# A change to a kernel

A Trainium2 kernel in Tile for eight cores. Each change is traced through the code before it is run; then its result is given, and at the end why.

## The inputs

From the reference program:

~~~python
kernel_name = 'mk_xattn_ffn_d1_seqx_r2_c568e7'
~~~

The reference program's inputs, by name, type and shape, before any split over the cores:

~~~text
x: bfloat16 [8, 512, 512]
ctx_1024: bfloat16 [8, 512, 512]
L0_xattn_Wq: bfloat16 [512, 512]
L0_xattn_bq: bfloat16 [512]
L0_xattn_Wk: bfloat16 [512, 512]
L0_xattn_bk: bfloat16 [512]
L0_xattn_Wv: bfloat16 [512, 512]
L0_xattn_bv: bfloat16 [512]
L0_xattn_Wo: bfloat16 [512, 512]
L0_xattn_bo: bfloat16 [512]
L0_ffn_w_gate: bfloat16 [1536, 512]
L0_ffn_w_up: bfloat16 [1536, 512]
L0_ffn_w_down: bfloat16 [512, 1536]
~~~

## The kernel

This version passes the check below. Parts that the changes do not touch are left out, as marked.

~~~python
import numpy as np
import concourse.bass as bass
from concourse import mybir, bass_isa
from concourse.libnrt import PhysicalAddress, get_dma_mask_from_physical, logical_to_physical_core_id
F32 = mybir.dt.float32
BF = mybir.dt.bfloat16
# ... lines 7 to 12 stand in the diff
ALL = [list(range(8))]
ROWS = ("core_a", "core_b", "hbm")
S, E, NH, D = 512, 512, 16, 32
def input_shard_spec():
    return {
        "x": (ROWS, None, None),
        "ctx_1024": (ROWS, None, None),
        "L0_ffn_w_gate": (ROWS, None),
# ... lines 21 to 23 left out
def _tables():
# ... lines 25 to 27 left out
    emb = np.concatenate([f, f], axis=-1)
    cos = np.tile(np.cos(emb).T, (4, 1))
    sin = np.tile(np.sin(emb).T, (4, 1))
    ident = np.eye(128)
# ... lines 32 to 38 left out
    for e in range(128):
        sel[e, 0, e // 32] = sel[e, 1, 4 + e // 32] = 1.0
    pairs = np.zeros((128, 32))
    for h in range(8):
        pairs[h, h % 4 // 2] = 1.0
    return np.concatenate([ident, rot, sel.reshape(128, 16), pairs, cos, sin], axis=1).astype(ml_dtypes.bfloat16)
class Plan:
    def __init__(self):
# ... lines 47 to 55 stand in the diff
            seen.add(name)
            fn(e)
        assert len(seen) == len(self.tasks)
ORDER = """
n1:V n0:V n3:V bp:T g0:V g3:V g1:V n2:V sd0:A ri0:V g2:V xn0:V sd1:A xn1:V fx0:T et:A
ri1:V bpe:V fx1:T fe0:V Pk0:T fe1:V xn2:V xn3:V fx2:T Qk0:A fx3:T fe2:V fe3:V Sk0:V Pq0:T T1k0:V
T2k0:V Rk0:T Qq0:A Ak0:V T2q0:V Sq0:V Rq0:T T1q0:V N0:T Aq0:V Pq1:T NT0:V MB201:T NU0:V Qq1:A MA00:T
H0:T V3:T da0:V T2q1:G HE0:V Sq1:V XB201:A da1:V V0:T VE3:V XA00:A LB201:G da2:V MB200:T VE0:A Rq1:T
da3:V LA00:G MB101:T XB200:A ea1:V Pk1:T ds:V T1q1:G XB101:A ea0:V MB100:T dq1:G Aq1:V Fo1:T Qk1:A Fo3:T
MA01:T es:V dq3:G Eo1:A V2:T Eo3:V XA01:A T2k1:V dq0:G T1k1:V Rk1:T XB100:A Sk1:V dq2:G Fo0:T Ak1:V
N1:T VE2:A LA01:G dc:V MA10:T MB110:T Eo0:A NT1:V dm2:G Pk2:T NU1:V dm3:G H1:T Pq2:T Qk2:A HE1:V
dm0:G XA10:A T1k2:V Fo2:T dm1:G T2k2:V V1:T XB110:A Eo2:V Sk2:V eq0:G w10:T Qq2:A VE1:V LB200:G w11:T
w1e0:A MB111:T T1q2:V eq1:G Sq2:V Rk2:T w1e1:A MA11:T T2q2:V N2:T LA10:G Ak2:V XB111:A Rq2:T ec:V Pk3:T
NT2:V em2b:G XA11:A em1b:G Aq2:V em0b:G em3a:G AM00:T Qk3:A NU2:V MB210:T em3b:G DN00:V MA21:T em0a:G DR00:V
XB210:A H2:T AD00:V Pq3:T LA11:G HE2:V T1k3:V XA21:A Sk3:V em2a:G AM10:T T2k3:V em1a:G MB121:T Qq3:A DN10:V
LA21:G DR10:V w2:T XB121:A AD10:V MB120:T T1q3:G w2e:V AT00:T Rk3:T Sq3:V XB120:A AT10:T AE00:V MA20:T slab:G
AE10:V N3:T LB210:G Ak3:V XA20:A MB211:T NT3:V AM01:T XB211:A LA20:G T2q3:V MB220:T DN01:V NU3:V Rq3:T DR01:V
XB220:A LB211:G H3:T MB221:T AD01:V HE3:V Aq3:V AT01:T XB221:A AM20:T LB220:G AE01:V MA30:T DN20:V AM11:T DR20:V
LB221:G XA30:A AD20:V AT20:T DN11:V MA31:T DR11:V LA30:G AE20:V MB130:T XA31:A AD11:V O1s:T AT11:T XB130:A LA31:G
MB230:T AE11:V O10:T O11:T XB230:A O12:T AM30:T MB131:T DN30:V LB230:G DR30:V MB231:T XB131:A AD30:V AM21:T AT30:T
XB231:A O0s:T DN21:V AE30:V DR21:V O00:T AD21:V O01:T LB231:G root:A O13:T AT21:T O02:T B1:V O03:T AM31:T
# ... lines 77 to 82 stand in the diff
    V, A, G, T = nc.vector, nc.scalar, nc.gpsimd, nc.tensor
    out = outs[0]
    pid = nc.partition_id()
    table = nc.inline_tensor(_tables(), "xattn_tables")
    with tc.sbuf_pool(name="keep", bufs=1) as keep:
        consts = keep.tile([128, 1328], BF, name="consts")
        ident = consts[:, 0:128]
        rot = consts[:, 128:256]
# ... lines 91 to 94 left out
        ones = keep.tile([128, 128], BF, name="ones")
        x1 = keep.tile([128, 4, 512], F32, name="x1")
        xn2T = [keep.tile([128, 512], BF, name=f"xqT{h}") for h in range(4)]
        wall = keep.tile([128, 8, 2304], BF, name="wall")
        w1all, w2all = wall[:, :, 0:1536], wall[:, :, 1536:2304]
        w1b = keep.tile([128, 4, 8, 128], BF, name="w1b")
        xn2 = keep.tile([128, 4, 512], BF, name="xn2")
        mx1 = keep.tile([128, 4], F32, name="mx1")
        def exchange(src, k, name):
            loc = keep.tile([128, 1], F32, name=f"loc_{name}")
            V.tensor_reduce(out=loc[:], in_=src, axis=AX.X, op=OP.max)
            got = keep.tile([128, 8], F32, name=f"got_{name}")
# ... lines 107 to 110 left out
            one = keep.tile([128, 1], F32, name=f"one_{name}")
            V.tensor_reduce(out=one[:], in_=got[:], axis=AX.X, op=OP.max)
            top = keep.tile([128, 1], F32, name=f"top_{name}")
            G.partition_all_reduce(top[:], one[:], 128, bass_isa.ReduceOp.max)
            return top
        def send_max(src, name):
            loc = keep.tile([128, 1], F32, name=f"loc_{name}")
            if src is not None:
                V.tensor_reduce(out=loc[:], in_=src, axis=AX.X, op=OP.max)
            got = keep.tile([128, 8], F32, name=f"got_{name}")
            return loc, got
        def send(loc, got, name):
            with tc.collective(replica_groups=ALL, shared_outs=[got[:]], sems=1, stream=name) as cc:
                (recv,) = cc.sems
                inc = cc.remote_dma_broadcast_einops(got[:], loc[:], remote_sem=recv, repeat="R p f -> S p (R f)")
                cc.wait_inc(recv, inc, acquire=[got[:]], expected_ns=1200)
        def receive(got, name):
            one = keep.tile([128, 1], F32, name=f"one_{name}")
            V.tensor_reduce(out=one[:], in_=got[:], axis=AX.X, op=OP.max)
            top = keep.tile([128, 1], F32, name=f"top_{name}")
            G.partition_all_reduce(top[:], one[:], 128, bass_isa.ReduceOp.max)
            return top
        def qscale(top, factor, name):
            sc = keep.tile([128, 1], F32, name=f"sc_{name}")
            if factor is None:
                V.tensor_scalar(out=sc[:], in0=top[:], scalar1=1.0 / 32767.0, scalar2=1e-12, op0=OP.mult, op1=OP.max)
            else:
                V.tensor_scalar(out=sc[:], in0=top[:], scalar1=factor[:, 0:1], scalar2=1.0 / 32767.0, op0=OP.mult, op1=OP.mult)
                V.tensor_scalar(out=sc[:], in0=sc[:], scalar1=1e-12, scalar2=None, op0=OP.max)
            inv = keep.tile([128, 1], F32, name=f"inv_{name}")
            V.reciprocal(out=inv[:], in_=sc[:])
            if factor is not None:
                V.tensor_scalar(out=inv[:], in0=inv[:], scalar1=factor[:, 0:1], scalar2=None, op0=OP.mult)
            return sc, inv
        with tc.sbuf_pool(name="att", bufs=1) as sb, tc.sbuf_pool(name="pw", bufs=3) as pw, tc.psum_pool(name="ps", bufs=2) as ps, tc.manual_schedule(engines={mybir.EngineType.PE, mybir.EngineType.DVE, mybir.EngineType.Activation, mybir.EngineType.Pool}):
# ... lines 146 to 151 left out
            G.memset(bo[:], 0.0)
# ... lines 153 to 161 left out
            for i, n in enumerate(("q", "k", "v")):
# ... lines 163 to 180 left out
            eps = keep.tile([128, 1], F32, name="eps")
            V.memset(eps[:], 1e-5)
            dummy = keep.tile([128, 1], F32, name="dummy")
            A.activation(dummy[:], eps[:], AF.Sqrt)
            bias = sb.tile([128, 3, 4], F32, name="bias")
            wm = ps.tile([128, 2, 512], F32, name="wm", tag="s")
# ... lines 187 to 189 left out
            def evac(eng, out, in_):
                if eng is A:
                    A.copy(out, in_)
# ... lines 193 to 196 left out
            def flip(src, b, name, tag="o"):
                tp = ps.tile([128, 4, 128], BF, name=f"tp_{name}{b}", tag=tag)
                for h in range(4):
                    T.transpose(tp[:, h, :], src[:, b, h * 128:(h + 1) * 128], ident)
                return tp
# ... lines 202 to 204 left out
            def project_v_mm(t):
                pv = ps.tile([128, 512], F32, name=f"pv{t}", tag="w")
# ... lines 207 to 209 left out
            def project_v_evac(t, eng):
                evac(eng, vv[:, t, :, 0:32], pvs[t][:].rearrange("p (h d) -> p h d", d=32))
# ... lines 212 to 215 left out
            def proj_mm(n, et):
                src, bi = srcs[n]
# ... lines 218 to 238 left out
            neg = sb.tile([8, 128], BF, name="neg")
            V.memset(neg[:], -1.04 * 0.5 / np.sqrt(D))
            sqs, bounds = {}, {}
            def square(n, et, eng):
                sq = pw.tile([128, 512], BF, name=f"sq{n}{et}", tag=f"sq{n}", bufs=1)
# ... lines 244 to 251 left out
            def norms_top(et):
                top = sb.tile([8, 1], F32, name=f"top{et}")
# ... lines 254 to 315 left out
            def attend_den(et, half):
                po = pos[et, half]
                dn = den[:, 2 * et + half].rearrange("p (a b) c -> p a b c", a=2)
# ... lines 319 to 335 left out
            def attend_bias(et, half, eng):
                dst, src = attT[:, et, 256 * half:256 * half + 256], pts[et, half][:].rearrange("p a b -> p (a b)")
# ... lines 338 to 400 left out
                be = sb.tile([128, 1], F32, name="be")
# ... lines 402 to 451 left out
            class Dequant:
                def __init__(self, raw, nb, name):
                    self.w, self.nb, self.name = raw.rearrange("p (b c) -> p b c", c=32), nb, name
                    self.am, self.sc, self.iv = (sb.tile([128, nb, 1], F32, name=f"{t}{name}") for t in ("am", "wsc", "wiv"))
                    self.qi = sb.tile([128, nb, 32], I16, name=f"wq{name}")
                    self.qf = sb.tile([128, nb, 32], BF, name=f"wf{name}")
                    self.dq = sb.tile([128, nb, 32], BF, name=f"dq{name}")
                    self.flat = self.dq[:].rearrange("p b c -> p (b c)")
                def amax(self, b0):
                    V.tensor_reduce(out=self.am[:, b0:b0 + 12].rearrange("p b c -> p (b c)"), in_=self.w[:, b0:b0 + 12], axis=AX.X, op=OP.max, apply_absolute_value=True)
                def scale(self):
                    V.tensor_scalar(out=self.sc[:], in0=self.am[:], scalar1=1.0 / 7.0, scalar2=1e-12, op0=OP.mult, op1=OP.max)
                    V.reciprocal(out=self.iv[:], in_=self.sc[:])
# ... lines 465 to 470 left out
            def gather_slab(dst, slab, name):
                with tc.collective(replica_groups=ALL, shared_outs=[dst[:]], sems=1, stream=name) as cc:
                    (recv,) = cc.sems
                    inc = cc.remote_dma_broadcast_einops(dst[:], slab[:], remote_sem=recv, repeat="R p f -> S p R f")
                    cc.wait_inc(recv, inc, acquire=[dst[:]])
            def slab1_T(hp):
                tp = ps.tile([128, 2, 3, 128], BF, name=f"tw{hp}", tag="o")
# ... lines 478 to 482 left out
            def slab2_T():
                tp = ps.tile([128, 12, 64], BF, name="tw2", tag="o")
# ... lines 485 to 490 left out
            sd = sb.tile([128, 4], F32, name="sd")
# ... lines 492 to 506 left out
            def flip_bias():
                bp = ps.tile([128, 12], BF, name="bp", tag="w")
                T.transpose(bp[:], braw[:], ident[0:12, 0:12])
                return bp
            warm_pe(11)
            plan = Plan()
            engs = {"T": T, "A": A, "V": V, "G": G}
            tiles = {}
            def do(fn, *args):
                return lambda e: fn(*args)
            def step(key, fn):
                def run(e):
                    tiles[key] = fn()
                return run
            def move(dst, key, view=None):
                def run(e):
                    src = tiles[key][:]
                    evac(engs[e], dst, src if view is None else src.rearrange(view[0], **view[1]))
                return run
            def add_norm():
                plan.add("bp", "T", step("bp", flip_bias))
                plan.add("bpe", "V", move(bias[:].rearrange("p a b -> p (a b)"), "bp"), deps=["bp"])
                for h in range(2):
# ... lines 530 to 532 left out
                    plan.add(f"sd{h}", "A", do(in_root, h), deps=[f"g{2 * h}", f"g{2 * h + 1}"])
                    plan.add(f"ri{h}", "V", do(in_rstd, h), deps=[f"sd{h}"])
                    for i in (2 * h, 2 * h + 1):
                        plan.add(f"xn{i}", "V", do(in_norm, i), deps=[f"ri{h}"])
                        plan.add(f"fx{i}", "T", step(f"fx{i}", lambda i=i: flip(xn, i, "x")), deps=[f"xn{i}"])
                        plan.add(f"fe{i}", "VA", move(xnT[:, :, 128 * i:128 * i + 128], f"fx{i}"), deps=[f"fx{i}"])
                plan.add("et", "A", do(exp_table), deps=["sd0", "sd1"])
            def add_proj(et):
                for n in ("k", "q"):
                    plan.add(f"P{n}{et}", "T", do(proj_mm, n, et), deps=[f"Rk{et - 1}", f"Rq{et - 1}"] if et else ["fe0", "fe1", "fe2", "fe3"] if n == "q" else [])
                    plan.add(f"Q{n}{et}", "A", do(proj_evac, n, et), deps=[f"P{n}{et}", "bpe"])
                    for w, (wn, tab) in enumerate((("t2", sin), ("t1", cos))):
                        plan.add(f"T{2 - w}{n}{et}", "VG", (lambda n, wn, tab: lambda e: rot_mul(n, et, wn, tab, engs[e]))(n, wn, tab), deps=[f"Q{n}{et}"])
                    plan.add(f"S{n}{et}", "VG", (lambda n: lambda e: square(n, et, engs[e]))(n), deps=[f"Q{n}{et}"] + ([f"N{et - 1}"] if et else []))
# ... lines 547 to 553 left out
            def add_scores(et):
                for piece, tm, ta in (("A", 0.31, 0.79), ("B1", 0.43, 1.0), ("B2", 0.31, 0.79)):
                    for pr in range(2):
                        m = f"M{piece}{et}{pr}"
                        plan.add(m, "T", do(scores_mm, et, piece, pr), deps=[f"Ak{et}", f"Aq{et}"])
                        x_ = f"X{piece}{et}{pr}"
                        plan.add(x_, "A", do(scores_exp, et, piece, pr), deps=[m, f"HE{et}", "et"])
                        if piece != "B1":
                            plan.add(f"L{piece}{et}{pr}", "G", do(causal_mask, et, piece, pr), deps=[x_])
            def add_attend(et, half):
# ... lines 564 to 570 left out
                plan.add(f"AE{k}", "VA", (lambda e: attend_bias(et, half, engs[e])), deps=[f"AT{k}"])
            def add_dequant():
                for c in range(4):
                    plan.add(f"da{c}", "V", do(d1.amax, 12 * c))
                plan.add("ds", "V", do(d1.scale), deps=[f"da{c}" for c in range(4)])
                for c in range(4):
                    plan.add(f"dq{c}", "G", do(d1.quant, 12 * c), deps=["ds"])
                plan.add("dc", "V", do(d1.clamp), deps=[f"dq{c}" for c in range(4)])
                for c in range(4):
                    plan.add(f"dm{c}", "G", do(d1.mul, 12 * c, 12 * c, 12), deps=["dc"])
                for c in range(2):
                    plan.add(f"ea{c}", "V", do(d2.amax, 12 * c))
                plan.add("es", "V", do(d2.scale), deps=["ea0", "ea1"])
                for c in range(2):
                    plan.add(f"eq{c}", "G", do(d2.quant, 12 * c), deps=["es"])
                plan.add("ec", "V", do(d2.clamp), deps=["eq0", "eq1"])
                for r in range(4):
                    plan.add(f"em{r}a", "G", do(d2.mul, 4 * r, 6 * r, 4), deps=["ec"])
                    plan.add(f"em{r}b", "G", do(d2.mul, 16 + 2 * r, 6 * r + 4, 2), deps=["ec"])
                for hp in range(2):
                    plan.add(f"w1{hp}", "T", step(f"w1{hp}", lambda hp=hp: slab1_T(hp)), deps=[f"dm{c}" for c in range(4)])
                    plan.add(f"w1e{hp}", "VA", move(slab1[:, hp * 768:hp * 768 + 768], f"w1{hp}", ("p a b c -> p (a b c)", {})), deps=[f"w1{hp}"])
                plan.add("w2", "T", step("w2", slab2_T), deps=[f"em{r}{c}" for r in range(4) for c in "ab"])
                plan.add("w2e", "VA", move(slab2, "w2", ("p a b -> p (a b)", {})), deps=["w2"])
                plan.add("slab", "G", do(gather_slab, wall, slab, "w"), deps=["w1e0", "w1e1", "w2e"])
            def add_out():
                for b in range(4):
                    plan.add(f"Fo{b}", "T", step(f"Fo{b}", lambda b=b: flip(wo, b, "wo")))
                    plan.add(f"Eo{b}", "AV", move(wT["o"][:, :, 128 * b:128 * b + 128], f"Fo{b}"), deps=[f"Fo{b}"])
                for half in range(2):
                    for sbk in range(2):
                        i = 2 * half + sbk
                        last = [f"A{n}3" for n in "kq"] + [f"VE{t}" for t in range(4)] + [f"AE2{half}"] if half == 0 else ["MB231", f"AE2{half}"]
                        plan.add(f"O{i}s", "T", do(out_acc, half, (), True, False, (sbk,)), deps=last)
# ... lines 605 to 608 left out
                exps = [f"X{p}{et}{pr}" for p in ("A", "B1", "B2") for et in range(4) for pr in range(2)]
                plan.add("root", "A", do(sqrt_table), deps=exps)
                for half in range(2):
# ... lines 612 to 614 left out
                    for i in (a_, b_):
                        plan.add(f"y{i}", "AV", (lambda i: lambda e: out_norm(i, engs[e]))(i), deps=[f"rr{half}"])
                        plan.add(f"z{i}", "V", do(out_max, i), deps=[f"y{i}"])
                        plan.add(f"k{i}", "AV", (lambda i: lambda e: keep_x1(i, engs[e]))(i), deps=[f"y{i}"])
                plan.add("far", "V", do(far_rows), deps=[f"AD{et}{h}" for et in range(4) for h in range(2)])
                plan.add("cnt", "T", step("cnt", count_far), deps=["far", "O33"])
                plan.add("flag", "V", lambda e: V.tensor_copy(out=flag[:], in_=tiles["cnt"][:]), deps=["cnt"])
            def add_v():
                for t in range(4):
                    plan.add(f"V{t}", "T", do(project_v_mm, t))
                    plan.add(f"VE{t}", "VA", (lambda t: lambda e: project_v_evac(t, engs[e]))(t), deps=[f"V{t}"])
# ... lines 626 to 628 left out
            add_proj(0)
            add_scores(0)
            add_v()
            for et in range(1, 4):
                add_proj(et)
                add_scores(et)
            for et in range(4):
                for half in range(2):
# ... lines 637 to 643 stand in the diff
            for par in range(2):
                src = w1all.rearrange("p (k two) (hg c) -> p k two hg c", two=2, c=192)[:, :, par, :, 128:192]
                G.tensor_copy(out=w1b[:, :, :, par * 64:par * 64 + 64], in_=src)
            with tc.If(nc.values_load(flag[0:1, 0:1], min_val=0, max_val=128) > 0):
                attention_with_max()
            top = exchange(mx1[:], 4, "x")
            pT = []
            for h in range(4):
                p = ps.tile([128, 512], BF, name=f"pT{h}", tag="w" if h % 2 else "o")
# ... lines 653 to 658 stand in the diff
                if h % 2 == 0:
                    V.tensor_scalar(out=qi[:], in0=pT[h][:], scalar1=ix[:, 0:1], scalar2=None, op0=OP.mult)
                    V.tensor_copy(out=xn2T[h][:], in_=qi[:])
# ... lines 662 to 679 stand in the diff
                o_ = h * 384 + off
# ... lines 681 to 697 stand in the diff
                        self.last = ap
# ... lines 699 to 910 stand in the diff
                    root = PhysicalAddress.from_phys(logical_to_physical_core_id(arm.logical - rank, arm.node_id_4, trn_type="TRN2"), node_id=arm.node_id_4)
                    if rank == 0:
                        cc.wait_entry_barrier(synchronizes=[t[:] for t in yall])
                        total = sum(bin(get_dma_mask_from_physical(logical_to_physical_core_id(arm.logical + r, arm.node_id_4, trn_type="TRN2"), root.phys)).count("1") for r in range(1, 8))
                        for i in range(4):
                            cc.wait_inc(cc.sems[i], total, acquire=[yall[i][:]], expected_ns=2000)
                    else:
                        mask = get_dma_mask_from_physical(arm.pa.phys, root.phys)
                        for i in range(4):
                            cc.remote_dma(yall[i][:, rank - 1, :], ys[i][:], remote_sem=cc.sems[i], pid=root.pnc, routing_id=root.rid, dma_engine_mask=mask)
            with tc.If(pid == 0):
                for i in range(4):
                    nc.sync.dma_start(out=out[1:8, i * 128:(i + 1) * 128, :].rearrange("r p f -> p r f"), in_=yall[i][:])
~~~

## The check

Each version is built for the chip and then run in the instruction-level simulator with its race detector on. The run must end, and the outputs must be finite and agree with the reference within bounds. A version can fail by a data race, a semaphore race, a deadlock, NaN or inf, wrong values, a read of memory that it has not written, or a refusal by the build. The simulator fills memory that was never written with NaN and refuses most reads of bytes that still belong to an earlier tile. Tile gives a tile its slot at its first write; tiles of one tag take their slots in the order in which the code first writes them, while other ready work may be reordered; a deadlock over slots is found when the kernel is built.

## Change 1, to the kernel above

~~~diff
--- before.py
+++ after.py
@@ -7,6 +7,7 @@
 F16 = mybir.dt.float16
 I16 = mybir.dt.int16
 U16 = mybir.dt.uint16
+I32 = mybir.dt.int32
 AF = mybir.ActivationFunctionType
 OP = mybir.AluOpType
 AX = mybir.AxisListType
@@ -47,9 +48,9 @@
         self.tasks = {}
     def add(self, name, engines, fn, deps=()):
         self.tasks[name] = (engines, fn, deps)
-    def emit(self):
+    def emit(self, order):
         seen = set()
-        for word in ORDER.split():
+        for word in order.split():
             name, e = word.split(":")
             engines, fn, deps = self.tasks[name]
             assert e in engines and name not in seen and all(d in seen for d in deps), word
@@ -77,6 +78,21 @@
 AE21:V B0:V O3s:T DN31:V C1:V C0:V DR31:V O30:T rs0:A AD31:V O31:T O32:T rr0:V AT31:T far:V y1:A
 O2s:T AE31:V O20:T y0:A O33:T z1:V O21:T O22:T k1:A B3:V O23:T k0:A cnt:T B2:V C3:V C2:V
 z0:V rs1:A rr1:V flag:V y2:V y3:A z2:V k3:A k2:A z3:V
+"""
+FFN_ORDER = """
+g0:T sx32k:V g1:T ag0:V cg0:A g2:T ag1:V gp0:V cg1:A g3:T ag2:V gp1:V cg2:A g4:T ag3:V gp2:V
+cg3:A g5:T ag4:V g6:T gp3:V cg4:A ag5:V u0:T ag6:V cg5:A gp4:V cg6:A lg:V gp5:V sdg:G u1:T
+au0:V ong:V gtop:V cu0:A tpg:G u2:T au1:V flg:V cu1:A ing:V sg:V u3:T ig:V sgu:V au2:V qg0:G
+sgk:V qg5:G tq:V cu2:A qg2:V qg4:V u4:T au3:V ts:A qg3:G si2:A tu:V qg1:G si4:A tf:V u5:T
+au4:V ta:G si0:A sq2:G u6:T low:V au5:V cu4:A sq0:G neg:V cu5:A au6:V sdh:G si1:A gm2:V lu:V
+onh:V gm0:V sq4:G cu6:A tph:G cu3:A gm4:V sdu:G flh:V sq1:V si3:A inh:V onu:V ih:V tpu:G gm1:V
+q32:G q30:A flu:V sq3:V inu:V s3u:V iu:V q31:G gm3:V si5:A qu1:V s3k:V qu0:V qu2:G pr1:V qu3:A
+pr0:V ab1:V sq5:G ab0:A pr2:V gm5:V q34:A q33:G om0:V om1:V qu4:G pr3:V ab2:A qu5:G hold:V pr4:V
+ab3:A om2:V q35:G ab4:A om3:V pr5:V om4:V wk0:T ab5:V wk1:T om5:V wk2:T lo:V sdo:G wk3:T wk4:T
+ono:V tpo:G wk5:T flo:V wk6:T ino:V s4:V i4:V wk7:T dq00:V dq01:A dq12:G dq22:V dc00:V dc22:V dc12:A
+dq10:G dm00:T dc01:V dq02:V dq30:G dq21:A dc10:V dc02:V dm01:T dq20:A dc21:V dq11:G dc30:V dq31:V dq32:A dc20:V
+dm02:T dc11:V dc31:A dc32:V dm10:T y0:V dm11:T dm12:T dm20:T y1:V dm21:T dm22:T dm30:T y2:V dm31:T dm32:T
+y3:V
 """
 def kernel(tc, ins, outs):
     nc = tc.nc
@@ -637,7 +653,7 @@
                     add_attend(et, half)
             add_dequant()
             add_out()
-            plan.emit()
+            plan.emit(ORDER)
             warm = keep.tile([128, 1], F32, name="warm")
             G.tensor_copy(out=warm[:], in_=slab[:, 0:1])
             G.partition_all_reduce(warm[:], warm[:], 128, bass_isa.ReduceOp.max)
@@ -653,6 +669,9 @@
                 for i in range(4):
                     T.transpose(p[:, i * 128:(i + 1) * 128], xn2[:, i, h * 128:(h + 1) * 128], ident)
                 pT.append(p)
+            idle = ps.tile([128, 512], F32, name="idle", tag="s")
+            for j in range(4):
+                T.matmul(idle[:], lhsT=xn2[:, 0, 0:128], rhs=xn2[:, 0, :], start=True, stop=True)
             sx, ix = qscale(top, None, "x")
             for h in range(4):
                 qi = sb.tile([128, 512], I16, name=f"xi{h}")
@@ -662,18 +681,28 @@
                 else:
                     A.activation(qi[:], pT[h][:], AF.Copy, scale=ix[:, 0:1])
                     V.tensor_copy(out=xn2T[h][:], in_=qi[:])
-        with tc.sbuf_pool(name="ffn", bufs=1) as sb, tc.sbuf_pool(name="ft", bufs=2) as ft, tc.psum_pool(name="pf", bufs=4) as pf, tc.manual_schedule(engines={mybir.EngineType.DVE, mybir.EngineType.Activation}):
+        with tc.sbuf_pool(name="ffn", bufs=1) as sb, tc.sbuf_pool(name="ft", bufs=3) as ft, tc.psum_pool(name="pf", bufs=4) as pf, tc.manual_schedule(engines={mybir.EngineType.PE, mybir.EngineType.DVE, mybir.EngineType.Activation, mybir.EngineType.Pool}):
             NP = 6
             yall = [sb.tile([128, 7, 512], BF, name=f"yall{i}") for i in range(4)]
             g_raw = sb.tile([128, 12, 512], BF, name="g_raw")
             u_raw = sb.tile([128, 12, 512], BF, name="u_raw")
-            o = sb.tile([128, 12, 512], BF, name="o")
-            mg = sb.tile([128, NP], F32, name="mg")
-            mu = sb.tile([128, NP + 1], F32, name="mu")
-            loc2 = sb.tile([128, 2], F32, name="loc2")
+            o = u_raw
+            ob = sb.tile([128, 4, 12, 128], BF, name="ob")
+            ys = [sb.tile([128, 512], BF, name=f"y{i}") for i in range(4)]
+            mg = sb.tile([128, 7], F32, name="mg")
+            mu = sb.tile([128, 7], F32, name="mu")
             pre = sb.tile([128, 1], F32, name="pre")
             V.memset(pre[:], 0.0)
             A.activation(pre[:], pre[:], AF.Sigmoid)
+            low = sb.tile([128, 1], I32, name="low")
+            tl = {}
+            def column(name, dt=F32):
+                return keep.tile([128, 1], dt, name=name)
+            cols = {n: column(n) for n in ("sx32k", "s32g", "rg", "ig", "sg", "sgu", "sgk", "tf", "gtop", "loc_h", "s32u", "ru", "iu", "s32h", "rh", "ih", "s3u", "s3k", "s32o", "ro", "i4", "s4", "m4", "top_g", "top_u", "top_h", "top_o", "one_g", "one_u", "one_h", "one_o", "loc_g", "loc_u", "loc_o")}
+            tq, ts, tu = column("tq", I16), column("ts", F16), column("tu", U16)
+            gots = {n: keep.tile([128, 8], F32, name=f"got_{n}") for n in "guho"}
+            def c_(n):
+                return cols[n][:, 0:1]
             def dpos(b):
                 return (b % 4) * 2 + b // 4 if b < 8 else (4 + b % 2) * 2 + (b - 8) // 2
             def lhs(off, b, h):
@@ -681,17 +710,29 @@
                 if b < 8:
                     return w1all[:, b, o_:o_ + 128]
                 return w1b[:, b - 8, 2 * h + off // 192, :]
-            def mms(off, pr, name):
-                p = pf.tile([128, 2, 512], F32, name=f"{name}{pr}", tag="p")
-                for c in range(2):
-                    for h in range(4):
-                        T.matmul(p[:, c, :], lhsT=lhs(off, 2 * pr + c, h), rhs=xn2T[h][:], start=(h == 0), stop=(h == 3))
-                return p
             def pair(t, pr):
                 return t[:, 2 * pr:2 * pr + 2, :]
+            def blocks(j):
+                return range(2 * j, 2 * j + 2) if j < 5 else range(j + 5, j + 6)
+            def mms(m, j):
+                bl = blocks(j)
+                p = pf.tile([128, len(bl), 512], F32, name=f"{m}{j}", tag="p")
+                for c, b in enumerate(bl):
+                    for h in range(4):
+                        T.matmul(p[:, c, :], lhsT=lhs(0 if m == "g" else 192, b, h), rhs=xn2T[h][:], start=(h == 0), stop=(h == 3))
+                tl[m, j] = p
+            def amax(m, j):
+                V.tensor_reduce(out=(mg if m == "g" else mu)[:, j:j + 1], in_=tl[m, j][:], axis=AX.XY, op=OP.max, apply_absolute_value=True)
+            def copy(m, j, eng):
+                bl = blocks(j)
+                dst = (g_raw if m == "g" else u_raw)[:, bl[0]:bl[-1] + 1, :]
+                if eng is V:
+                    V.tensor_copy(out=dst, in_=tl[m, j][:])
+                else:
+                    A.copy(dst, tl[m, j][:])
             class Running:
-                def __init__(self, name, op):
-                    self.op, self.last, self.n = op, None, 0
+                def __init__(self, name):
+                    self.last, self.n = None, 0
                     self.bufs = [sb.tile([128, 2, 512], BF, name=f"{name}{i}") for i in range(2)]
                 def add(self, ap):
                     if self.last is None:
@@ -699,212 +740,174 @@
                         return
                     nxt = self.bufs[self.n % 2][:]
                     self.n += 1
-                    V.tensor_tensor(out=nxt, in0=self.last, in1=ap, op=self.op)
+                    V.tensor_tensor(out=nxt, in0=self.last, in1=ap, op=OP.max)
                     self.last = nxt
                 def finish(self, out):
                     t = self.bufs[self.n % 2]
-                    V.tensor_tensor(out=t[:, 0, :], in0=self.last[:, 0, :], in1=self.last[:, 1, :], op=self.op)
-                    V.tensor_tensor(out=t[:, 1, 0:256], in0=t[:, 0, 0:256], in1=t[:, 0, 256:512], op=self.op)
-                    V.tensor_reduce(out=out, in_=t[:, 1, 0:256], axis=AX.X, op=self.op)
-            def scaled(t, name, s32, fac, top):
-                V.tensor_scalar(out=s32[:], in0=top, scalar1=fac, scalar2=32767e-12, op0=OP.mult, op1=OP.max)
-                V.reciprocal(out=t[:], in_=s32[:])
-            def column(name):
-                return keep.tile([128, 1], F32, name=name)
-            gpos = Running("gpos", OP.max)
+                    V.tensor_tensor(out=t[:, 0, :], in0=self.last[:, 0, :], in1=self.last[:, 1, :], op=OP.max)
+                    V.tensor_tensor(out=t[:, 1, 0:256], in0=t[:, 0, 0:256], in1=t[:, 0, 256:512], op=OP.max)
+                    V.tensor_reduce(out=out, in_=t[:, 1, 0:256], axis=AX.X, op=OP.max)
+            gpos, omax = Running("gpos"), Running("omax")
+            def scale(eng, out, in_, s):
+                if eng is A:
+                    A.activation(out, in_, AF.Copy, scale=s)
+                elif eng is G:
+                    G.tensor_scalar(out=out, in0=in_, scalar1=s, scalar2=1.0, op0=OP.mult, op1=OP.mult)
+                else:
+                    V.tensor_scalar(out=out, in0=in_, scalar1=s, scalar2=None, op0=OP.mult)
+            def times(out, in_, s, k=None):
+                if k is None:
+                    V.tensor_scalar(out=c_(out), in0=c_(in_), scalar1=s, scalar2=None, op0=OP.mult)
+                else:
+                    V.tensor_scalar(out=c_(out), in0=c_(in_), scalar1=s, scalar2=k, op0=OP.mult, op1=OP.mult)
+            def floor32(n, fac):
+                V.tensor_scalar(out=c_(f"s32{n}"), in0=c_(f"top_{n}"), scalar1=c_(fac), scalar2=32767e-12, op0=OP.mult, op1=OP.max)
+            def inverse(n):
+                V.reciprocal(out=c_(f"r{n}"), in_=c_(f"s32{n}"))
+            def top(n):
+                G.partition_all_reduce(cols[f"top_{n}"][:], cols[f"one_{n}"][:], 128, bass_isa.ReduceOp.max)
+            def one(n):
+                V.tensor_reduce(out=c_(f"one_{n}"), in_=gots[n][:], axis=AX.X, op=OP.max)
+            def gate_q(pr, eng):
+                tl["qg", pr] = ft.tile([128, 2, 512], I16, name=f"qg{pr}", tag="q", bufs=9)
+                scale(eng, tl["qg", pr][:], pair(g_raw, pr), c_("ig"))
+            def gate_sig(pr):
+                tl["sig", pr] = ft.tile([128, 2, 512], F16, name=f"sig{pr}", tag="sig")
+                A.activation(tl["sig", pr][:], tl["qg", pr][:], AF.Sigmoid, scale=c_("sg"))
+            def gate_sq(pr, eng):
+                tl["sq", pr] = ft.tile([128, 2, 512], U16, name=f"sq{pr}", tag="sq")
+                scale(eng, tl["sq", pr][:], tl["sig", pr][:], 65536.0)
+            def gate_mul(pr):
+                V.tensor_tensor(out=pair(g_raw, pr), in0=tl["qg", pr][:], in1=tl["sq", pr][:], op=OP.mult)
+            def top_q(e):
+                V.tensor_scalar(out=tq[:], in0=c_("gtop"), scalar1=c_("ig"), scalar2=None, op0=OP.mult)
+            def top_sig(e):
+                A.activation(ts[:], tq[:], AF.Sigmoid, scale=c_("sg"))
+            def top_sq(e):
+                V.tensor_scalar(out=tu[:], in0=ts[:], scalar1=65536.0, scalar2=None, op0=OP.mult)
+            def top_mul(e):
+                V.tensor_tensor(out=c_("tf"), in0=tq[:], in1=tu[:], op=OP.mult)
+            def top_all(e):
+                G.partition_all_reduce(cols["loc_h"][:], cols["tf"][:], 128, bass_isa.ReduceOp.max)
+            def top_low(e):
+                V.tensor_scalar(out=low[:], in0=c_("loc_h"), scalar1=c_("sgu"), scalar2=0.28, op0=OP.mult, op1=OP.is_lt)
+            def negative_side(e):
+                with tc.If(nc.values_load(low[0:1, 0:1], min_val=0, max_val=1) > 0):
+                    for pr in range(NP):
+                        sig = ft.tile([128, 2, 512], F16, name=f"nsig{pr}", tag="sig")
+                        sq = ft.tile([128, 2, 512], U16, name=f"nsq{pr}", tag="sq")
+                        A.activation(sig[:], tl["qg", pr][:], AF.Sigmoid, scale=c_("sg"))
+                        V.tensor_scalar(out=sq[:], in0=sig[:], scalar1=65536.0, scalar2=None, op0=OP.mult)
+                        pg = ft.tile([128, 2, 512], BF, name=f"npg{pr}", tag="ab", bufs=2)
+                        V.tensor_tensor(out=pg[:], in0=tl["qg", pr][:], in1=sq[:], op=OP.mult)
+                        V.tensor_reduce(out=c_("gtop"), in_=pg[:], axis=AX.XY, op=OP.min)
+                        V.scalar_tensor_tensor(out=c_("loc_h"), in0=c_("gtop"), scalar=-1.0, in1=c_("loc_h"), op0=OP.mult, op1=OP.max)
+            def up_q(pr, eng):
+                tl["qu", pr] = ft.tile([128, 2, 512], I16, name=f"qu{pr}", tag="q", bufs=9)
+                scale(eng, tl["qu", pr][:], pair(u_raw, pr), c_("iu"))
+            def gate_q3(pr, eng):
+                tl["q3", pr] = ft.tile([128, 2, 512], I16, name=f"q3{pr}", tag="q3")
+                scale(eng, tl["q3", pr][:], pair(g_raw, pr), c_("ih"))
+            def prod(pr):
+                V.tensor_tensor(out=pair(o, pr), in0=tl["q3", pr][:], in1=tl["qu", pr][:], op=OP.mult)
+            def prod_abs(pr, eng):
+                tl["ab", pr] = ft.tile([128, 2, 512], BF, name=f"ab{pr}", tag="ab", bufs=2)
+                if eng is A:
+                    A.activation(tl["ab", pr][:], pair(o, pr), AF.Abs)
+                else:
+                    V.tensor_scalar(out=tl["ab", pr][:].bitcast(U16), in0=pair(o, pr).bitcast(U16), scalar1=0x7FFF, scalar2=None, op0=OP.bitwise_and)
+            def awake(j):
+                if j == 0:
+                    tl["awake"] = pf.tile([128, 512], F32, name="awake", tag="p")
+                T.matmul(tl["awake"][:], lhsT=ident, rhs=o[:, 11, :], start=True, stop=True)
+            def down_q(i, t, eng):
+                tl["q4", i, t] = ft.tile([128, 4, 128], I16, name=f"q4{i}{t}", tag="q4", bufs=4)
+                scale(eng, tl["q4", i, t][:], o[:, 4 * t:4 * t + 4, i * 128:i * 128 + 128], c_("i4"))
+            def down_c(i, t, eng):
+                dst = ob[:, i, 4 * t:4 * t + 4]
+                if eng is A:
+                    A.copy(dst, tl["q4", i, t][:])
+                else:
+                    V.tensor_copy(out=dst, in_=tl["q4", i, t][:])
+            def down_mm(i, t):
+                if t == 0:
+                    tl["dn", i] = pf.tile([128, 512], F32, name=f"dn{i}", tag="p")
+                for b in range(4 * t, 4 * t + 4):
+                    T.matmul(tl["dn", i][:], lhsT=ob[:, i, b, :], rhs=w2all[:, :, dpos(b) * 64:dpos(b) * 64 + 64], start=(b == 0), stop=(b == 11))
+            def down_y(i):
+                V.scalar_tensor_tensor(out=ys[i][:], in0=tl["dn", i][:], scalar=c_("s4"), in1=x1[:, i, :], op0=OP.mult, op1=OP.add)
+                nc.sync.dma_start(out=out[0, i * 128:(i + 1) * 128, :], in_=ys[i][:])
+            def on(fn, pr):
+                return lambda e: fn(pr, engs[e])
+            plan = Plan()
+            def add_max(n, src, fac):
+                plan.add(f"l{n}", "V", do(V.tensor_reduce, c_(f"loc_{n}"), src, AX.X, OP.max) if n in "gu" else do(omax.finish, c_("loc_o")), deps=tl["deps"])
+                add_far(n, fac, f"l{n}")
+            def add_far(n, fac, dep):
+                plan.add(f"sd{n}", "G", do(send, cols[f"loc_{n}"], gots[n], n), deps=[dep])
+                plan.add(f"on{n}", "V", do(one, n), deps=[f"sd{n}"])
+                plan.add(f"tp{n}", "G", do(top, n), deps=[f"on{n}"])
+                plan.add(f"fl{n}", "V", do(floor32, n, fac), deps=[f"tp{n}"] + ([] if fac == "sx" else ["sgu"] if n == "h" else ["s3u"]))
+                plan.add(f"in{n}", "V", do(inverse, n), deps=[f"fl{n}"])
+            cols["sx"] = sx
+            J = range(7)
+            for m in "gu":
+                for j in J:
+                    plan.add(f"{m}{j}", "T", do(mms, m, j), deps=[f"{m}{j - 1}"] if j else [] if m == "g" else ["g6"])
+                    plan.add(f"a{m}{j}", "V", do(amax, m, j), deps=[f"{m}{j}"])
+                    plan.add(f"c{m}{j}", "AV", (lambda m, j: lambda e: copy(m, j, engs[e]))(m, j), deps=[f"a{m}{j}"])
+            def copied(m, pr):
+                return [f"c{m}{pr}"] if pr < 5 else [f"c{m}5", f"c{m}6"]
+            plan.add("sx32k", "V", do(times, "sx32k", "sx", 32767.0))
             for pr in range(NP):
-                p = mms(0, pr, "g")
-                A.copy(pair(g_raw, pr), p[:])
-                V.tensor_reduce(out=mg[:, pr:pr + 1], in_=p[:], axis=AX.XY, op=OP.max, apply_absolute_value=True)
-                if pr < NP - 1:
-                    gpos.add(pair(g_raw, pr))
-            locg, gotg = send_max(mg[:], "g")
-            send(locg, gotg, "g")
-            sx32k = column("sx32k")
-            V.tensor_scalar(out=sx32k[:], in0=sx[:], scalar1=32767.0, scalar2=None, op0=OP.mult)
-            gpos.add(pair(g_raw, NP - 1))
-            topg = receive(gotg, "g")
-            s32g, rg, ig, sg = column("s32g"), column("rg"), column("ig"), column("sg")
-            scaled(rg, "g", s32g, sx[:, 0:1], topg[:])
-            V.tensor_scalar(out=ig[:], in0=rg[:], scalar1=sx32k[:, 0:1], scalar2=None, op0=OP.mult)
-            V.tensor_scalar(out=sg[:], in0=s32g[:], scalar1=1.0 / 32767.0, scalar2=None, op0=OP.mult)
-            qgs, sigs = {}, {}
-            def gate_q(pr):
-                qg = ft.tile([128, 2, 512], I16, name=f"qg{pr}", tag="qg", bufs=4)
-                if pr in (0, 1, 3):
-                    V.tensor_scalar(out=qg[:], in0=pair(g_raw, pr), scalar1=ig[:, 0:1], scalar2=None, op0=OP.mult)
-                else:
-                    A.activation(qg[:], pair(g_raw, pr), AF.Copy, scale=ig[:, 0:1])
-                qgs[pr] = qg
-            def gate_sig(pr):
-                sig = ft.tile([128, 2, 512], F16, name=f"sig{pr}", tag="sig", bufs=3)
-                A.activation(sig[:], qgs[pr][:], AF.Sigmoid, scale=sg[:, 0:1])
-                sigs[pr] = sig
-            gmin = Running("gmin", OP.min)
-            sqs = {}
-            def gate_sq(pr):
-                sq = ft.tile([128, 2, 512], U16, name=f"sq{pr}", tag="sq")
-                V.tensor_scalar(out=sq[:], in0=sigs[pr][:], scalar1=65536.0, scalar2=None, op0=OP.mult)
-                sqs[pr] = sq
-            def gate_mul(pr):
-                V.tensor_tensor(out=pair(g_raw, pr), in0=qgs[pr][:], in1=sqs[pr][:], op=OP.mult)
-            def gate_min(pr):
-                gmin.add(pair(g_raw, pr))
-            def up(pr):
-                p = mms(192, pr, "u")
-                V.tensor_reduce(out=mu[:, pr:pr + 1], in_=p[:], axis=AX.XY, op=OP.max, apply_absolute_value=True)
-                A.copy(pair(u_raw, pr), p[:])
-            tq = keep.tile([128, 1], I16, name="tq")
-            ts = keep.tile([128, 1], F16, name="ts")
-            tu = keep.tile([128, 1], U16, name="tu")
-            tf = column("tf")
-            gtop = column("gtop")
-            gate_q(0)
-            gate_q(1)
-            gate_sig(0)
-            up(0)
-            gate_sig(1)
-            gpos.finish(gtop[:])
-            gate_sq(0)
-            gate_q(2)
-            V.tensor_scalar(out=tq[:], in0=gtop[:], scalar1=ig[:, 0:1], scalar2=None, op0=OP.mult)
-            up(1)
-            A.activation(ts[:], tq[:], AF.Sigmoid, scale=sg[:, 0:1])
-            gate_sig(2)
-            gate_mul(0)
-            gate_sq(1)
-            V.tensor_scalar(out=tu[:], in0=ts[:], scalar1=65536.0, scalar2=None, op0=OP.mult)
-            gate_q(3)
-            up(2)
-            gate_sig(3)
-            V.tensor_tensor(out=tf[:], in0=tq[:], in1=tu[:], op=OP.mult)
-            gate_mul(1)
-            gate_sq(2)
-            gate_min(0)
-            gate_q(4)
-            up(3)
-            gate_sig(4)
-            gate_mul(2)
-            gate_min(1)
-            gate_q(5)
-            up(4)
-            gate_sq(3)
-            gate_sig(5)
-            up(5)
-            gate_mul(3)
-            locu, gotu = send_max(mu[:, 0:NP], "u")
-            send(locu, gotu, "u")
-            gate_min(2)
-            gate_sq(4)
-            gate_min(3)
-            gate_mul(4)
-            topu = receive(gotu, "u")
-            s32u, ru, iu = column("s32u"), column("ru"), column("iu")
-            gate_sq(5)
-            gate_min(4)
-            gate_mul(5)
-            gate_min(5)
-            gm = column("gm")
-            loch, goth = send_max(None, "h")
-            gmin.finish(gm[:])
-            V.scalar_tensor_tensor(out=loch[:], in0=gm[:], scalar=-1.0, in1=tf[:], op0=OP.mult, op1=OP.max)
-            send(loch, goth, "h")
-            scaled(ru, "u", s32u, sx[:, 0:1], topu[:])
-            V.tensor_scalar(out=iu[:], in0=ru[:], scalar1=sx32k[:, 0:1], scalar2=None, op0=OP.mult)
-            sgu, sgk = column("sgu"), column("sgk")
-            V.tensor_scalar(out=sgu[:], in0=sg[:], scalar1=1.0 / 65536.0, scalar2=None, op0=OP.mult)
-            V.tensor_scalar(out=sgk[:], in0=sgu[:], scalar1=32767.0, scalar2=None, op0=OP.mult)
-            s32h, rh, ih = column("s32h"), column("rh"), column("ih")
-            qus, q3s, abss = {}, {}, {}
-            def up_q(pr, eng):
-                qu = ft.tile([128, 2, 512], I16, name=f"qu{pr}", tag="qu", bufs=6)
-                if eng is V:
-                    V.tensor_scalar(out=qu[:], in0=pair(u_raw, pr), scalar1=iu[:, 0:1], scalar2=None, op0=OP.mult)
-                else:
-                    A.activation(qu[:], pair(u_raw, pr), AF.Copy, scale=iu[:, 0:1])
-                qus[pr] = qu
-            def gate_q3(pr, eng):
-                q3 = ft.tile([128, 2, 512], I16, name=f"q3{pr}", tag="q3", bufs=3)
-                if eng is V:
-                    V.tensor_scalar(out=q3[:], in0=pair(g_raw, pr), scalar1=ih[:, 0:1], scalar2=None, op0=OP.mult)
-                else:
-                    A.activation(q3[:], pair(g_raw, pr), AF.Copy, scale=ih[:, 0:1])
-                q3s[pr] = q3
-            omax = Running("omax", OP.max)
-            m4 = sb.tile([128, 2], F32, name="m4")
-            def prod(pr):
-                V.tensor_tensor(out=pair(o, pr), in0=q3s[pr][:], in1=qus[pr][:], op=OP.mult)
-            def prod_abs(pr):
-                ab = ft.tile([128, 2, 512], BF, name=f"ab{pr}", tag="ab", bufs=3)
-                A.activation(ab[:], pair(o, pr), AF.Abs)
-                abss[pr] = ab
-            def prod_max(pr):
-                omax.add(abss[pr][:])
-            up_q(0, V)
-            up_q(1, A)
-            up_q(2, V)
-            up_q(3, A)
-            toph = receive(goth, "h")
-            scaled(rh, "h", s32h, sgu[:, 0:1], toph[:])
-            V.tensor_scalar(out=ih[:], in0=rh[:], scalar1=sgk[:, 0:1], scalar2=None, op0=OP.mult)
-            gate_q3(0, V)
-            gate_q3(1, A)
-            prod(0)
-            gate_q3(2, V)
-            prod_abs(0)
-            prod(2)
-            up_q(4, A)
-            prod(1)
-            prod_abs(2)
-            gate_q3(3, V)
-            prod(3)
-            prod_abs(1)
-            prod_max(0)
-            up_q(5, V)
-            gate_q3(4, V)
-            prod(4)
-            prod_abs(3)
-            prod_max(2)
-            gate_q3(5, V)
-            prod(5)
-            prod_abs(4)
-            prod_max(1)
-            V.tensor_reduce(out=m4[:, 0:1], in_=pair(o, NP - 1), axis=AX.XY, op=OP.max, apply_absolute_value=True)
-            prod_max(3)
-            prod_max(4)
-            omax.finish(m4[:, 1:2])
-            loco, goto_ = send_max(m4[:], "o")
-            send(loco, goto_, "o")
-            s3u, s3k = column("s3u"), column("s3k")
-            V.tensor_scalar(out=s3u[:], in0=s32h[:], scalar1=s32u[:, 0:1], scalar2=1.0 / (32767.0 * 32767.0), op0=OP.mult, op1=OP.mult)
-            V.tensor_scalar(out=s3k[:], in0=s3u[:], scalar1=32767.0, scalar2=None, op0=OP.mult)
-            s32o, ro, i4, s4 = column("s32o"), column("ro"), column("i4"), column("s4")
-            top4 = receive(goto_, "o")
-            scaled(ro, "o", s32o, s3u[:, 0:1], top4[:])
-            V.tensor_scalar(out=i4[:], in0=ro[:], scalar1=s3k[:, 0:1], scalar2=None, op0=OP.mult)
-            ob = sb.tile([128, 4, 12, 128], BF, name="ob")
-            ys = [sb.tile([128, 512], BF, name=f"y{i}") for i in range(4)]
-            def quant_o(i):
-                c = slice(i * 128, i * 128 + 128)
-                q4 = ft.tile([128, 12, 128], I16, name=f"q4{i}", tag="q4")
-                step = 4 if i == 0 else 12
-                for b0 in range(0, 12, step):
-                    V.tensor_scalar(out=q4[:, b0:b0 + step], in0=o[:, b0:b0 + step, c], scalar1=i4[:, 0:1], scalar2=None, op0=OP.mult)
-                    if i == 0:
-                        V.tensor_copy(out=ob[:, i, b0:b0 + step], in_=q4[:, b0:b0 + step])
-                    else:
-                        A.copy(ob[:, i, b0:b0 + step], q4[:, b0:b0 + step])
-            quant_o(0)
-            V.tensor_scalar(out=s4[:], in0=s32o[:], scalar1=1.0 / 32767.0, scalar2=None, op0=OP.mult)
-            quant_o(1)
+                plan.add(f"gp{pr}", "V", (lambda pr: lambda e: gpos.add(pair(g_raw, pr)))(pr), deps=copied("g", pr) + ([f"gp{pr - 1}"] if pr else []))
+            plan.add("gtop", "V", do(gpos.finish, c_("gtop")), deps=["gp5"])
+            tl["deps"] = [f"ag{j}" for j in J]
+            add_max("g", mg[:], "sx")
+            plan.add("ig", "V", lambda e: times("ig", "rg", c_("sx32k")), deps=["ing", "sx32k"])
+            plan.add("sg", "V", do(times, "sg", "s32g", 1.0 / 32767.0), deps=["flg"])
+            plan.add("sgu", "V", do(times, "sgu", "sg", 1.0 / 65536.0), deps=["sg"])
+            plan.add("sgk", "V", do(times, "sgk", "sgu", 32767.0), deps=["sgu"])
+            for pr in range(NP):
+                plan.add(f"qg{pr}", "VAG", on(gate_q, pr), deps=copied("g", pr) + ["ig"])
+                plan.add(f"si{pr}", "A", do(gate_sig, pr), deps=[f"qg{pr}", "sg"])
+                plan.add(f"sq{pr}", "VG", on(gate_sq, pr), deps=[f"si{pr}"])
+                plan.add(f"gm{pr}", "V", do(gate_mul, pr), deps=[f"sq{pr}", f"gp{min(pr + 1, 5)}"])
+            plan.add("tq", "V", top_q, deps=["gtop", "ig"])
+            plan.add("ts", "A", top_sig, deps=["tq", "sg"])
+            plan.add("tu", "V", top_sq, deps=["ts"])
+            plan.add("tf", "V", top_mul, deps=["tu"])
+            plan.add("ta", "G", top_all, deps=["tf"])
+            plan.add("low", "V", top_low, deps=["ta", "sgu"])
+            plan.add("neg", "V", negative_side, deps=["low"] + [f"qg{pr}" for pr in range(NP)])
+            add_far("h", "sgu", "neg")
+            plan.add("ih", "V", lambda e: times("ih", "rh", c_("sgk")), deps=["inh", "sgk"])
+            tl["deps"] = [f"au{j}" for j in J]
+            add_max("u", mu[:], "sx")
+            plan.add("iu", "V", lambda e: times("iu", "ru", c_("sx32k")), deps=["inu", "sx32k"])
+            plan.add("s3u", "V", lambda e: times("s3u", "s32h", c_("s32u"), 1.0 / (32767.0 * 32767.0)), deps=["flh", "flu"])
+            plan.add("s3k", "V", do(times, "s3k", "s3u", 32767.0), deps=["s3u"])
+            for pr in range(NP):
+                plan.add(f"qu{pr}", "VAG", on(up_q, pr), deps=copied("u", pr) + ["iu"])
+                plan.add(f"q3{pr}", "VAG", on(gate_q3, pr), deps=[f"gm{pr}", "ih"])
+                plan.add(f"pr{pr}", "V", do(prod, pr), deps=[f"q3{pr}", f"qu{pr}"])
+                plan.add(f"ab{pr}", "AV", on(prod_abs, pr), deps=[f"pr{pr}"])
+                plan.add(f"om{pr}", "V", (lambda pr: lambda e: omax.add(tl["ab", pr][:]))(pr), deps=[f"ab{pr}"] + ([f"om{pr - 1}"] if pr else []))
+            plan.add("hold", "V", do(int), deps=["om1"])
+            tl["deps"] = ["om5"]
+            for j in range(8):
+                plan.add(f"wk{j}", "T", do(awake, j), deps=["pr5"] + ([f"wk{j - 1}"] if j else ["u6"]))
+            add_max("o", None, "s3u")
+            plan.add("i4", "V", lambda e: times("i4", "ro", c_("s3k")), deps=["ino", "s3k"])
+            plan.add("s4", "V", do(times, "s4", "s32o", 1.0 / 32767.0), deps=["flo"])
             for i in range(4):
-                if i < 2:
-                    quant_o(i + 2)
-                p = pf.tile([128, 512], F32, name=f"dn{i}", tag="p")
-                for b in range(12):
-                    T.matmul(p[:], lhsT=ob[:, i, b, :], rhs=w2all[:, :, dpos(b) * 64:dpos(b) * 64 + 64], start=(b == 0), stop=(b == 11))
-                V.scalar_tensor_tensor(out=ys[i][:], in0=p[:], scalar=s4[:, 0:1], in1=x1[:, i, :], op0=OP.mult, op1=OP.add)
-                nc.scalar.dma_start(out=out[0, i * 128:(i + 1) * 128, :], in_=ys[i][:])
+                for t in range(3):
+                    k = f"{i}{t}"
+                    plan.add(f"dq{k}", "VGA", (lambda i, t: lambda e: down_q(i, t, engs[e]))(i, t), deps=["i4"])
+                    plan.add(f"dc{k}", "VA", (lambda i, t: lambda e: down_c(i, t, engs[e]))(i, t), deps=[f"dq{k}"])
+                    plan.add(f"dm{k}", "T", do(down_mm, i, t), deps=[f"dc{k}", "wk7"] + ([f"dm{i}{t - 1}"] if t else [f"dm{i - 1}2"] if i else []))
+                plan.add(f"y{i}", "V", do(down_y, i), deps=[f"dm{i}2", "s4"])
+            plan.emit(FFN_ORDER)
             with tc.collective(replica_groups=ALL, shared_outs=[t[:] for t in yall], sems=4, stream="y") as cc:
                 for arm in tc.SwitchCoreId([mybir.EngineType.Pool], n=512):
                     rank = arm.logical % 8
~~~

### Trace

1. The diff, hunk by hunk.
 - `I32` added; `Plan.emit(order)` takes the string; `FFN_ORDER` added.
 - `idle` PSUM tile, tag "s", four matmuls on `xn2`.
 - The FFN schedule becomes manual on PE, DVE, Activation and Pool; `ft` default bufs 2 → 3; `o = u_raw`; `mg`, `mu` are [128, 7]; many `keep` columns.
 - `mms` splits into seven jobs on tag "p" (bufs 4).
 - `gmin` is replaced by a guarded `negative_side`; qg and qu share tag "q" (bufs 9); "ab" has 2, "q4" has 4.
 - Sends go in order g, h, u, o; stores move to the sync queue.

2. Do the assertions in `emit` hold? Walking the string: `cg0` follows `ag0`; `gp5` follows `cg5` and `cg6`; `lg` follows `ag6`; `neg` follows `low` and qg0, 5, 2, 4, 3, 1; `lu` follows `au6`; `s3u` follows `flh` and `flu`; `pr5` follows `q35` and `qu5`; `wk7` precedes `dm00`; `dm32` follows `dc31` and `dc32`. The families are complete: twelve dq, twelve dc, twelve dm, wk0 to wk7, and the named scalars with `hold`, whose function is just `int()`. Engine letters lie in each allowed set (`sq1:V`, `q30:A`, `dc31:A`). No assertion trips.

3. PSUM tag "p": the largest tile is [128, 2, 512] F32, two banks, times 4 = 8 banks, which is all of PSUM. g4 needs g0: `ag0`, `cg0` come first. u0 is tile eight and takes g3's place: `cg3` is before it. u3 takes g6's: `cg6` is before. u6 takes u2's: `cu2` is before. Every u copy, the late `cu3:A` included, precedes `wk0`, so `awake` finds a free slot; dn0 to dn3 take the three other slots and awake's. No cycle. Each matmul writes one bank, and groups of four have start on h == 0 only. `awake` and `idle` are write-only, always start=True, so stale bits do not matter.

4. `blocks`: j = 0 gives 0, 1; j = 4 gives 8, 9; j = 5 gives 10; j = 6 gives 11. All twelve blocks are copied and all seven columns of `mg` and `mu` are written before `lg` and `lu`. `copied(m, 5)` names both c5 and c6. No unwritten maximum is read.

5. Tag "q", nine slots: qg0, 5, 2, 4, 3, 1, then qu1, qu0, qu2. qu3 needs a released qg; gm2, gm0, gm4, gm1 and gm3 and the branch all precede it. qu4 and qu5 come after `gm5`. Closed.

6. Does the branch starve tags "sig" and "sq"? Before `neg`, si2, si4, si0 fill three sig slots; `sq2` and `sq0` have read two, but `sq4:G` comes after `neg`, so si4's slot stays held. Of sq, sq2 and sq0 are held, since `gm2` and `gm0` come later; one slot is free. Strict rotation would make nsig1 want si4's slot and nsq1 want sq2's, both released only after the branch. Slots come from a free pool, taken at first write, so nsig tiles use the two free slots and nsq tiles the single one. Inside, `V.tensor_tensor(out=pg[:], in0=tl["qg", pr][:], in1=sq[:]` releases nsq0 before nsq1 is written on the same engine. With three buffers the branch just fits.

7. Tags "ab", "q3", "q4". ab1 and ab0 fill both; the first `omax.add` only keeps ab0's AP, so it is held until `om1`, which precedes `ab2`. Then ab4 follows `om2`, ab5 follows `om3`. q32, q30, q31 are freed by pr1, pr0, pr2 before q34, q33 and q35. For q4, the fifth tile dq10 follows `dc00`; dq02 follows `dc01`; dq21 brings live tiles to 10, 02, 30, 21, exactly four; dq31 and dq32 make 20, 11, 31, 32, again four. It closes.

8. `o = u_raw`: `prod(pr)` overwrites pair pr, whose readers are only `up_q(pr)`, and `plan.add(f"pr{pr}"...` depends on `qu{pr}`. `lu` reads `mu`, not u_raw. For g_raw, `gate_mul(0)` overwrites pair 0, kept as `gpos.last` until gp1; the dependency `gp{min(pr + 1, 5)}` covers it, and qg0 was read earlier through si0. In `finish`, n = 5, last is bufs[0] and t is bufs[1]; disjoint.

9. Is dropping the minimum wrong? The real SiLU minimum is about -0.2785. `low` is `loc_h * sgu < 0.28`, `loc_h` being the core's positive top after the all-reduce. If it is at least 0.28, no negative magnitude can exceed it; otherwise the branch folds `-gtop` into `loc_h`. Each core decides alone, and no collective lies inside the branch, so send order agrees across cores. `low` is I32, 0 or 1, within the load bounds. `gtop` is overwritten only after `tq`.

10. Engine legality. Pool tasks (`qg0`, `sq2`, `q32`, `dq12` and others) read and write SBUF tiles only; PSUM is read by V and A. A sigmoid that rounds to 1.0 in F16 gives 65536 into U16, formerly cast on VectorE and now partly on Pool; the Trainium skill does not say how Pool saturates there. `bitcast(U16)` with `0x7FFF`: the Trainium skill's DVE scalar page states AND is exact on raw bits, with the low 16 written back; that is the absolute value of bf16. `V.tensor_reduce` in `add_max` is passed positionally as out, in, axis, op, the order in which its keywords are printed; its signature is not shown.

11. Moved reads: `sx` enters as `cols["sx"]`; `sx32k` precedes `ig`; `s32u` and `s32h` precede `s3u`; `sgk` precedes `ih`; `s3k` precedes `i4`. `m4` is never written nor read. Each `got` is read by `one` only after its send's `wait_inc(... acquire=[got[:]])`. `xn2`, read by `idle`, is read already by the transposes.

12. Space: the FFN pools now hold 28,672 (yall) + 36,864 (g, u, ob) + 4,096 + 8,192 + 18,432 (q) + 18,432 (sig, sq, q3) + 4,096 + 4,096, about 122,880 bytes per partition; formerly about 143,360. The added columns are small. No overflow.

13. Weighing: no certain fault was found. The riskiest new access is the branch's nsq tiles with two slots held; the free-pool allotment and the in-branch `tensor_tensor` reader close it. Leftover doubts are positional arguments, Pool's cast, and a branch inside a manual schedule. The forecast is that the version will pass.

Verdict before the run: it passes the check (chance of passing: 75 in 100).

### Result

The version deadlocked.

~~~text
concourse.bass_interp.DeadlockException: Deadlock detected!
Tile nsig0_1646 (needed by I-1645, BassTileConditionalBlock from kernel.py::795) is waiting for a slot of tag 'sig' of pool 'ft' (bufs=3); only 1 of that tag's slots is held (by sig4_1607), but this control-flow block can't start until as many are free as its body uses.
If the tiles on a line above must be live at the same time, raise bufs= for their tag or give some of them another tag.
Core 0, ins I-1694, InstTensorCopy from kernel.py::732 deadlocked waiting for instruction I-1645, BassTileConditionalBlock from kernel.py::795 to start in instruction I-1694
Core 0, ins I-1695, InstTensorReduce from kernel.py::725 deadlocked waiting for instruction I-1645, BassTileConditionalBlock from kernel.py::795 to start in instruction I-1695
Core 0, ins I-1697, InstRemoteDMABroadcastHostgenTriggerAnt from kernel.py::139 deadlocked waiting for instruction I-1645, BassTileConditionalBlock from kernel.py::795 to start in instruction I-1697
Core 0, ins I-1698, InstRegisterAlu from kernel.py::139 deadlocked waiting for instruction I-1697, InstRemoteDMABroadcastHostgenTriggerAnt from kernel.py::139 to start in instruction I-1698
Core 0, ins I-1699, InstRemoteDMABroadcastHostgenTriggerAnt from kernel.py::141 deadlocked waiting for instruction I-1693, InstTensorScalarPtr from kernel.py::804 to complete in instruction I-1699
Core 0, ins I-1699, InstRemoteDMABroadcastHostgenTriggerAnt from kernel.py::141 deadlocked waiting for instruction I-1697, InstRemoteDMABroadcastHostgenTriggerAnt from kernel.py::139 to complete in instruction I-1699
Core 0, ins I-1699, InstRemoteDMABroadcastHostgenTriggerAnt from kernel.py::141 deadlocked waiting for instruction I-1698, InstRegisterAlu from kernel.py::139 to start in instruction I-1699
Core 0, ins I-1700, InstRemoteWaitInc from kernel.py::142 deadlocked waiting for instruction I-1699, InstRemoteDMABroadcastHostgenTriggerAnt from kernel.py::141 to complete in instruction I-1700
[cut]
~~~

## Trying a fix

The message says that `nsig0` waits for tag "sig" (bufs=3): only `sig4` is held, but the block needs as many slots free as its body uses, and two free are too few. `FFN_ORDER` emits `si2`, `si4`, `si0` before `neg:V`; `sq2` and `sq0` release two tiles, while `sq4:G`, reader of `sig4`, stands after `neg`. Thus the block waits for a release ordered behind it, and `sdh`'s sends wait too. The `tag="sig"` line in `negative_side` sets this off. The next line repeats the slip: `sq2` and `sq0` stay held until `gm2` and `gm0`, also after `neg`. The branch has to find its slots free on entry. Tags of its own supply that at both places without moving any task in `FFN_ORDER`. The printed message is cut.

~~~diff
--- before.py
+++ after.py
@@ -795,6 +795,6 @@
                 with tc.If(nc.values_load(low[0:1, 0:1], min_val=0, max_val=1) > 0):
                     for pr in range(NP):
-                        sig = ft.tile([128, 2, 512], F16, name=f"nsig{pr}", tag="sig")
-                        sq = ft.tile([128, 2, 512], U16, name=f"nsq{pr}", tag="sq")
+                        sig = ft.tile([128, 2, 512], F16, name=f"nsig{pr}", tag="nsig", bufs=2)
+                        sq = ft.tile([128, 2, 512], U16, name=f"nsq{pr}", tag="nsq", bufs=2)
                         A.activation(sig[:], tl["qg", pr][:], AF.Sigmoid, scale=c_("sg"))
                         V.tensor_scalar(out=sq[:], in0=sig[:], scalar1=65536.0, scalar2=None, op0=OP.mult)
~~~

No tile outside the branch uses "nsig" or "nsq", and no "ab" tile is live before `neg`, so the block finds every slot free. The two tags add four buffers of 2,048 bytes, 8,192 per partition; with the trace's 122,880 the FFN pools reach about 131,072, below the former 143,360. Pool's narrow casts, the branch inside a manual schedule and an ordering fault hidden behind the deadlock remain as risks, but the patch most likely passes. Chance of passing: 80 in 100.

The patched version was refused by the build.

~~~text
(TensorTensor: I-380)Source Kernel "test_kernel:timed_kernel"File "kernel.py",line 482 [ERROR] [NCC_EBIR028] Integer TensorTensor operation mult requires matching dtypes for all operands, got in0=bfloat16 in1=float32 out=int16 - All operands of an integer TensorTensor operation on Pool must have the same dtype. Shift operations are the exception where in1 (shift amount) must be uint32.
~~~

### A second try, on top of the first

The first fault no longer shows: the new message names no deadlock, but a build refusal at another place. Pool may not run an integer `mult` TensorTensor with in0=bfloat16, in1=float32, out=int16. The change adds 16 lines ahead of line 482, so that is line 466 of the first listing, left out and likely the body of `Dequant.quant`: the int16 `self.qi` from raw weights and the float32 `self.iv`. Neither the change nor the first patch edits that line; what exposed it is not visible. The repair has to make the same product without an integer TensorTensor on Pool. `iv` holds one value per block of 32, so a Pool `tensor_scalar` per block with a [128, 1] scalar supplies it, the form `scale` uses. `dq{c}` and `eq{c}` share the method; both are mended.

~~~diff
--- before.py
+++ after.py
@@ -479,4 +479,7 @@
                     V.tensor_scalar(out=self.sc[:], in0=self.am[:], scalar1=1.0 / 7.0, scalar2=1e-12, op0=OP.mult, op1=OP.max)
                     V.reciprocal(out=self.iv[:], in_=self.sc[:])
+                def quant_blocks(self, b0):
+                    for b in range(b0, b0 + 12):
+                        G.tensor_scalar(out=self.qi[:, b, :], in0=self.w[:, b, :], scalar1=self.iv[:, b, :], scalar2=1.0, op0=OP.mult, op1=OP.mult)
                 def quant(self, b0):
                     G.tensor_tensor(out=self.qi[:, b0:b0 + 12], in0=self.w[:, b0:b0 + 12], in1=self.iv[:, b0:b0 + 12].to_broadcast([128, 12, 32]), op=OP.mult)
@@ -591,5 +594,5 @@
                 plan.add("ds", "V", do(d1.scale), deps=[f"da{c}" for c in range(4)])
                 for c in range(4):
-                    plan.add(f"dq{c}", "G", do(d1.quant, 12 * c), deps=["ds"])
+                    plan.add(f"dq{c}", "G", do(d1.quant_blocks, 12 * c), deps=["ds"])
                 plan.add("dc", "V", do(d1.clamp), deps=[f"dq{c}" for c in range(4)])
                 for c in range(4):
@@ -599,5 +602,5 @@
                 plan.add("es", "V", do(d2.scale), deps=["ea0", "ea1"])
                 for c in range(2):
-                    plan.add(f"eq{c}", "G", do(d2.quant, 12 * c), deps=["es"])
+                    plan.add(f"eq{c}", "G", do(d2.quant_blocks, 12 * c), deps=["es"])
                 plan.add("ec", "V", do(d2.clamp), deps=["eq0", "eq1"])
                 for r in range(4):
~~~

Each task now issues 12 Pool `tensor_scalar` instructions, 72 in all, over the same blocks, with the same product and the same int16 output; engine and plan order stay. The multiplication by 1.0 changes no value. The method body replaced is not printed, so an extra step in it would be lost. Another refused Pool instruction, perhaps an int16 or uint16 `tensor_scalar` of the FFN, may still stand behind this one. Passing is somewhat more likely than not. Chance of passing: 60 in 100.

The patched version passed the check.

The run confirms both mends in the simulator's check, not on a chip: private tags cure the slot deadlock for the check, and the per-block `tensor_scalar` removes the refused form. The first patch was run alone and was refused by the build; the second was never run without the first. The patch adds no order, but takes 8,192 bytes per partition and puts 72 Pool instructions in place of six tasks' bodies. The second try said that the replaced method body is not printed, but its own diff prints it as context: the `G.tensor_tensor` of `quant` is line 482, the line that the message names, with bfloat16 `self.w`, float32 `self.iv` and int16 `self.qi`. Whether `quant` holds a further line is not shown.

## Why change 1 failed

The rule comes from the first message: a conditional block starts only once as many slots of a tag are free as the tiles first written in its body use. Two free were too few, so the demand on `sig` exceeds two, presumably all three; the message prints no count. Before the change the FFN part had no block there: the minimum ran as straight code through `gmin`, and no slot demand had to be met at once.

What makes the hold permanent is Pool's order: `sdh:G` stands before `sq4:G` and depends on `neg`. The circle is block, slot, `sq4`, `sdh`, block. That tag `sq` was short as well is likely but was not run.

The second rule comes from the build: an integer TensorTensor on Pool needs one dtype for all operands, shifts excepted. The new code's mixed products in `gate_mul` and `prod` run on VectorE, outside that rule. Why the first version passed with the unedited line is not shown.

On a chip. The build stops while the instructions are being ordered, so no program exists and nothing reaches a chip.

The trace in hindsight. Step 6 reached the right place and closed it wrongly: "Slots come from a free pool, taken at first write". It assumed that tiles inside the branch get slots one at a time and reuse those freed inside it. A conditional block is scheduled as one unit, so its slots must be free before it starts.

The step had already found sig4 held with `sq4:G` after `neg`, and sq2 and sq0 held. Setting those against six `nsig` and six `nsq` writes on three slots per tag would have raised the failure. It also did not follow Pool's order past `neg`.

Step 13 repeated the false closure, and named `nsq` where the message names `nsig0`. Step 2's check of named dependencies holds, but does not cover slot waits. The slot counts of steps 5 and 7 and the total of step 12 recount correctly.

Step 10 checked where Pool's operands lie and one narrow cast, not whether operand dtypes match. The line behind the build's refusal is left out of the first listing, so the code printed before that run could not show it. The patched version keeps the new Pool casts and passed.

To carry over. When a conditional block allocates pool tiles in a manual order, count the slots its body uses against those free before it starts, and check whether any held slot's last reader is ordered behind the block or behind something that waits for it.
